# A change to a kernel

A Trainium2 kernel in raw Bass. Each change is traced through the code before it is run; then its result is given, and at the end why.

## The inputs

From the reference program:

~~~python
kernel_name = 'mk_macaron_d1_jaxref_r8_a9ba8a'
_drawn_inputs = setup_inputs
def setup_inputs(seed: int=0):
    np.random.seed(seed)
    _w = jnp.asarray
    def _L0_attn_setup():
        import jax, jax.numpy as jnp
        import numpy as np
        NUM_HEADS = 16
        key = jax.random.key(seed)
        x = jax.random.normal(key, (4, 256, 128), dtype=jnp.float32)
        return {'x': x}
    _L0_attn_in = _L0_attn_setup()
    def _L0_ffn_setup():
        import jax, jax.numpy as jnp
        import numpy as np
        D_MODEL = 128
        NUM_EXPERTS = 8
        TOP_K = 2
        B, S = (4, 256)
        key = jax.random.key(seed)
        ks = jax.random.split(key, 7)
        scale_in = 1.0 / np.sqrt(D_MODEL)
        scale_hid = 1.0 / np.sqrt(2 * D_MODEL)
        return {'x': jax.random.normal(ks[0], (B, S, D_MODEL), dtype=jnp.float32), 'Wg': jax.random.normal(ks[1], (D_MODEL, NUM_EXPERTS), dtype=jnp.float32) * scale_in, 'bg': jnp.zeros((NUM_EXPERTS,), dtype=jnp.float32), 'W1': jax.random.normal(ks[2], (NUM_EXPERTS, D_MODEL, 2 * D_MODEL), dtype=jnp.float32) * scale_in, 'b1': jnp.zeros((NUM_EXPERTS, 2 * D_MODEL), dtype=jnp.float32), 'W2': jax.random.normal(ks[3], (NUM_EXPERTS, 2 * D_MODEL, D_MODEL), dtype=jnp.float32) * scale_hid, 'b2': jnp.zeros((NUM_EXPERTS, D_MODEL), dtype=jnp.float32)}
    _L0_ffn_in = _L0_ffn_setup()
    _d = {'L0_attn_x': _L0_attn_in['x'], 'L0_ffn_Wg': _L0_ffn_in['Wg'], 'L0_ffn_bg': _L0_ffn_in['bg'], 'L0_ffn_W1': _L0_ffn_in['W1'], 'L0_ffn_b1': _L0_ffn_in['b1'], 'L0_ffn_W2': _L0_ffn_in['W2'], 'L0_ffn_b2': _L0_ffn_in['b2']}
    _x0 = _d['L0_attn_x']
    _d['L0_attn_x'] = jax.random.normal(jax.random.fold_in(jax.random.key(seed), 1), (16, 512, 128), dtype=_x0.dtype)
    del _x0
    return _d
def setup_inputs(seed=0):
    import zlib
    import numpy as np
    out = dict(_drawn_inputs(seed))
    spreads = {'L0_ffn_bg': (0.0, 0.1), 'L0_ffn_b1': (0.0, 0.1), 'L0_ffn_b2': (0.0, 0.1)}
    factors = {}
    for name, (base, spread) in spreads.items():
        noise = np.random.default_rng([zlib.crc32(name.encode()), seed]).standard_normal(out[name].shape)
        drawn = base * np.exp(spread * noise) if base else spread * noise
        out[name] = jnp.asarray(drawn.astype(out[name].dtype))
    for name, factor in factors.items():
        out[name] = (out[name] * factor).astype(out[name].dtype)
    return out
~~~

## The kernel

This version passes the check below. Parts that the changes do not touch are left out, as marked.

~~~python
from contextlib import ExitStack
import concourse.bass as bass
import numpy as np
from concourse import mybir
P = 128
S, T, D = 16, 512, 128
J = T // P
E, F = 8, 256
C = F // P
TOPK = 2
AHEAD = 2
SMALL = 4
CHUNKS = 4
PAIR = E // CHUNKS
H, HD = 16, 8
Q = 4
G = H // Q
W = P // Q
UNITS = J * 2
RING = 6
SIDES = 2
EPS = 1e-5
CENTRED = float(T)
# ... lines 24 to 31 stand in the diff
WHOLE = S - NJOBS[0]
JOBS = WHOLE + S - NJOBS[1]
PLACES = {"f_": JOBS - WHOLE, "a_": 2, "r_": 4}
SORTED = sum(NJOBS)
TILES = 2 * MOST + E - 1
TILE0 = 0, 2 * NJOBS[0] + E - 1, 2 * SORTED + 2 * (E - 1)
REGION = MOST * T + T
ROWS = E * REGION
# ... lines 40 to 53 stand in the diff
ADDED = {(0, 3): 8, (0, 4): 9, (0, 7): 10, (1, 0): 11, (1, 3): 12, (1, 4): 13, (1, 7): 14, (2, 0): 15,
         (2, 3): 16, (2, 4): 17, (2, 7): 18, (3, 0): 19, (3, 3): 20, (3, 4): 21}
# ... lines 56 to 94 left out
def sorted_seq(q):
    return WHOLE + q if q < GROUP[1] else q - GROUP[1]
def group_of(q):
    return int(q >= GROUP[1])
# ... lines 99 to 106 left out
def uses(n):
    return len([k for k in range(n + 1) if side(k) == side(n)])
# ... lines 109 to 117 stand in the diff
def route_place(q):
    return q % PLACES["r_"]
def gate_row_place(n):
    return 1 if n == WHOLE else side(n)
def leg(n):
    return sum(n >= pause * UNITS for pause in PAUSES)
def early_base(q):
    return q
def early_at(n):
    return {early_base(q): q for q in range(EARLY)}.get(n)
def rows_slot(q):
    return 2 + q % 3 if q < EARLY else (q - EARLY) % XNS
# ... lines 130 to 133 left out
def build(nc, x_in, wg_in, bg_in, w1_rows, b1_in, w2_rows, b2_in, const_in, gates_dram, sorted_rows, tile_rows, out):
    with ExitStack() as ctx:
# ... lines 136 to 182 left out
        after = sb("after", [P, J])
# ... lines 184 to 189 left out
        slot = sb("slot", [P, XNS, TOPK, J], I32)
        home = sb("home", [P, SORTED, TOPK, J], I32)
# ... lines 192 to 194 left out
        gates = sb("gates_sorted", [P, SORTED, TOPK, J])
# ... lines 196 to 200 left out
        skip = sb("skip", [P, E])
        row = sb("row", [P, 2, TILES], I32)
# ... lines 203 to 209 stand in the diff
        jumped, rowf, needed, which, whichf = [
            scratch[:, 2 * TILES * E + E * MOST + k * TILES:2 * TILES * E + E * MOST + (k + 1) * TILES] for k in range(5)]
        upto = scratch[:, TILES * E:TILES * E + E * E].rearrange("p (e f) -> p e f", e=E)
        tile_rows_in = found[:, :, :, :, :].rearrange("p u k j d -> p (u k) (j d)")
# ... lines 214 to 219 left out
        pairs = cent[:, :, :].rearrange("p j d -> p (j d)"), square[:, :, :].rearrange("p h i -> p (h i)")
        shift, homef = pairs[1][:, 0:SLOTS], pairs[1][:, SLOTS:2 * SLOTS]
        ahead, before = [pairs[0][:, k * J * E * E:(k + 1) * J * E * E].rearrange("p (j e f) -> p j e f", j=J, e=E) for k in range(2)]
# ... lines 223 to 227 left out
        probs = sb("probs", [P, 4, 2, T])
        wide = sb("wide", [P, E * T])
# ... lines 230 to 284 left out
 a_turned a_operands a_scores a_probs a_mixed a_copied a_back a_recip a_normed a_added""".split()
        sm = {n: sem(n) for n in names}
        x_in_sems = sems("x_loaded", 7)
# ... lines 288 to 297 left out
        xs_in = x_in.rearrange("s (p j) d -> p s (j d)", j=J)
        xs_out = out.rearrange("s (p j) d -> p s (j d)", j=J)
# ... lines 300 to 306 stand in the diff
            return a <= t < b
        def tiles_stored(eng, t):
# ... lines 309 to 311 left out
        def _(sp):
            def load(s, n):
                sp.dma_start(X[:, s * J * D:(s + n) * J * D].rearrange("p (s c) -> p s c", s=n), xs_in[:, s:s + n]).then_inc(x_loaded(s), 16)
            def clear_tails(y):
                sp.wait_ge(sm["g_zrow"], y + 1)
                for e in range(E):
                    at = nc.sync.value_load(zrow[0:1, y, e:e + 1], min_val=0, max_val=ROWS - 2 * T)
                    sp.dma_start(sorted_rows[y][bass.ds(at, 2 * T), :].rearrange("(p a j) d -> p a (j d)", p=P, j=1),
                                 zeros[:, :].unsqueeze(1).to_broadcast([P, 2 * J, D])).then_inc(tail_cleared[y], 16)
            def load_tile(t):
                y = tiles_of(t)
                if t in TILE0:
                    sp.wait_ge(sm["g_row"], y + 1)
                    sp.wait_ge(tail_cleared[y], 16 * E)
                    for q in range(GROUP[y], GROUP[y + 1]):
                        sp.wait_ge(sent[q % XNS], 16 * TOPK * J * (q // XNS + 1))
# ... lines 328 to 330 left out
                sp.dma_start(tile_rows_in[:, t % 3, :],
                             sorted_rows[y][bass.ds(at, T), :].rearrange("(p j) d -> p (j d)", j=J)).then_inc(tile_in[t % 3], 16)
            def store_tile(t):
                sp.wait_ge(sm["t_out"], t + 1)
                at = tile_at(t) * T
                sp.dma_start(tile_rows[tiles_of(t)][at:at + T, :].rearrange("(p j) d -> p (j d)", j=J), tile_out[:, t % 2, :]).then_inc(tile_stored[t % 2], 16)
# ... lines 337 to 339 left out
            def store_whole(n):
                sp.wait_ge(sm["f_added"], n + 1)
                store(seq_of(n))
            def store_sorted(q):
                sp.wait_ge(sm["c_added"], q + 1)
                store(sorted_seq(q))
            def store_gates(n):
                sp.wait_ge(sm["f_gate_rows"], n + 1)
                sp.dma_start(gates_dram[side(n)].rearrange("e (j p) -> (e j) p", j=J), gate_rows[:, gate_row_place(n), :]).then_inc(sm["f_gates_stored"], 16)
            def spread_part(n, e):
                u = side(n)
                if e == 0:
                    sp.wait_ge(sm["f_gates_stored"], 16 * (n + 1))
                sp.dma_start(gates_on_all[u][:, e:e + AHEAD, :], gates_dram[u:u + 1, e:e + AHEAD, :].to_broadcast(
                    [P, AHEAD, T])).then_inc(gates_ahead[u] if e == 0 else gates_rest[u], 16)
# ... lines 355 to 372 left out
            def load_last(q):
                at = slice(q * PAIR, (q + 1) * PAIR)
                sp.dma_start(W1_last[:, at, :], w1_rows.rearrange("e d f -> d e f")[P - 1:P, at].to_broadcast([P, PAIR, F])).then_inc(w1_in[q], 16)
# ... lines 376 to 381 left out
            sp.wait_ge(sm["set_up"], 1)
            sp.dma_start(WG[0:P - 1, 0:E], wg_in[0:P - 1, :]).then_inc(sm["small_in"], 16)
# ... lines 384 to 386 left out
            load(1, 1)
# ... lines 388 to 390 left out
            load_w2(3)
            load(2, 2)
# ... lines 393 to 408 stand in the diff
            clear_tails(1)
            sync_stream(TILE0[1], TILE0[2], second_stream)
            for q in range(3):
                store_sorted(GROUP[1] + q)
            sp.wait_ge(sm["a_turned"], S * G)
            for e in range(0, E, AHEAD):
                spread_part(WHOLE, e)
            for n in range(WHOLE + 1, JOBS):
                sp.wait_ge(sm["f_scaled"], (n - 1) * E)
                spread_gates(n)
                if n >= WHOLE + 2:
                    sp.wait_ge(sm["f_scaled"], n * E - 1)
                    store_whole(n - 2)
                    for k in range(2):
                        sp.wait_ge(sm["f_scaled"], n * E + 1 + k)
                        store_sorted(GROUP[1] + 2 * (n - WHOLE) - 1 + k)
            for k in range(3):
                sp.wait_ge(sm["f_scaled"], (JOBS - 1) * E + 3 + k)
# ... lines 427 to 429 left out
            for h in range(2):
                sp.wait_ge(sm["f_added"], JOBS + h)
# ... lines 432 to 434 left out
            sp.wait_ge(sm["stored"], 16 * (S + 1))
# ... lines 436 to 462 left out
        def norm_pool(pool, a, n, u):
            pool.wait_ge(sm[a + "mean"], n + 1)
            nc.gpsimd.tensor_tensor(vare[a][:, u, :], moments[a][:, u, :, 1], each(EPSILON), ALU.add).then_inc(sm[a + "vare"], 1)
            if a in offset:
                nc.gpsimd.tensor_tensor(less[a][:, u, :], moments[a][:, u, :, 0], each(MINUS_ONE), ALU.mult).then_inc(sm[a + "vare"], 1)
                pool.wait_ge(sm[a + "vare"], 2 * n + 2)
            else:
                pool.wait_ge(sm[a + "vare"], n + 1)
            nc.gpsimd.tensor_tensor(rstd[a][:, u, :], vare[a][:, u, :], each(MINUS_HALF), ALU.pow).then_inc(sm[a + "rstd"], 1)
            if a in offset:
                pool.wait_ge(sm[a + "rstd"], 2 * n + 1)
                nc.gpsimd.tensor_tensor(offset[a][:, u, :], less[a][:, u, :], rstd[a][:, u, :], ALU.mult).then_inc(sm[a + "rstd"], 1)
        def rows_bank(n):
            return MISC if n == WHOLE else PREP
        def ffn_turn(pe, n):
# ... lines 478 to 483 left out
            elif n == WHOLE + 1:
                pe.wait_ge(sm["a_copied"], S * G // SIDES)
# ... lines 486 to 495 left out
        def ffn_logits(pe, n):
# ... lines 497 to 500 left out
            if n == WHOLE + 1:
                pe.wait_ge(sm["a_normed"], S * G // SIDES)
# ... lines 503 to 509 left out
        def ffn_turn_gates(pe, n):
            pe.wait_ge(sm["f_gate"], n + 1)
            pe.wait_ge(sm["f_lg"], n + 1)
            if n < WHOLE and early_at(n - 2) is not None:
                pe.wait_ge(sm["r_lg"], early_at(n - 2) + 1)
            if n < WHOLE and early_at(n - 3) is not None:
                pe.wait_ge(sm["r_pos"], early_at(n - 3) + 1)
# ... lines 517 to 519 left out
        def ffn_back(pe, n):
# ... lines 521 to 523 left out
            if early_at(n) is not None:
                pe.wait_ge(sm["r_xnT"], early_at(n) + 1)
# ... lines 526 to 528 left out
        def ffn_hidden(pe, m):
            n, e, u = m // E, m % E, side(m // E)
            if m < E:
                pe.wait_ge(sm["w1_low"], m // PAIR + 1)
# ... lines 533 to 535 left out
            for c in range(C):
                at = slice(c * P, (c + 1) * P)
                o = ps[:, hidden_bank(m, c), :]
                if m in (WHOLE * E, WHOLE * E + 1):
                    pe.wait_ge(sm["a_probs"], S * G * UNITS - 2 + m % 2)
# ... lines 541 to 545 left out
        def ffn_expert(pe, m):
            e = m % E
            o = ps[:, output_bank(m), :]
            if m == WHOLE * E:
                pe.wait_ge(sm["a_probs"], S * G * UNITS)
            reached(pe, sm["f_scaled"], m - 1)
            if m < E:
                pe.wait_ge(sm["w2_low"], m // PAIR + 1)
# ... lines 554 to 563 left out
        def early_tensor(pe, n, e):
# ... lines 565 to 570 left out
            if e == 1 and early_at(n - 2) is not None:
                pe.wait_ge(sm["f_lg"], min(n + 2, WHOLE))
                if early_at(n - 1) is not None:
                    pe.wait_ge(sm["r_lg"], early_at(n - 1) + 1)
# ... lines 575 to 690 left out
        def first_half_of_w1(act, q):
            act.wait_ge(sm["w1_shifted"], q + 1)
# ... lines 693 to 695 left out
        def second_half_of_w1(dve, q):
            dve.wait_ge(sm["w1_high"], q + 1)
            nc.vector.tensor_tensor(pair(weights, q)[:, :, 1, :], pair(W1s, q), pair(weights, q)[:, :, 0, :].bitcast(F32),
                                    ALU.subtract).then_inc(sm["w1_low"], 1)
# ... lines 700 to 702 left out
        def second_half_of_w2(pool, q):
            pool.wait_ge(sm["w2_high"], q + 1)
            nc.gpsimd.tensor_tensor(pair(weights, q)[:, :, 3, :], pair(W2, q), pair(weights, q)[:, :, 2, :].bitcast(F32),
                                    ALU.subtract).then_inc(sm["w2_low"], 1)
# ... lines 707 to 740 left out
        def ffn_stats(dve, n):
            if n < WHOLE:
                dve.wait_ge(x_loaded(seq_of(n)), 16)
            else:
                dve.wait_ge(sm["a_added"], (seq_of(n) + 1) * G // SIDES)
# ... lines 746 to 749 left out
        def ffn_norm_rows(dve, n):
            if n in (WHOLE, WHOLE + 1):
                q = max(k for k in range(SORTED) if rows_slot(k) == side(n))
                dve.wait_ge(sent[q % XNS], 16 * TOPK * J * (q // XNS + 1))
# ... lines 754 to 765 left out
        def last_add(dve, h):
            dve.wait_ge(sm["f_back"], JOBS + h)
            x = tokens(seq_of(JOBS - 1), h * J // 2, J // 2)
            nc.vector.tensor_tensor(x, x, ps[:, (PREP, TURN)[h], 0:T // 2], ALU.add).then_inc(sm["f_added"], 1)
# ... lines 770 to 778 left out
        def ffn_vector(dve, first, last):
# ... lines 780 to 786 left out
            def scale(m):
                n, e = m // E, m % E
                u = side(n)
                if e == 0:
                    if n == 0:
                        dve.wait_ge(sm["b2_set"], 1)
                    if n == WHOLE:
                        dve.wait_ge(sm["a_mixed"], S * G * J)
# ... lines 795 to 800 left out
                if e == AHEAD:
                    dve.wait_ge(gates_rest[u], 16 * (E // AHEAD - 1) * uses(n))
# ... lines 803 to 826 left out
            for n in range(first, last):
                for e in range(E):
# ... lines 829 to 868 left out
                    if n == WHOLE - 1:
# ... lines 870 to 872 left out
                            attn_low_rows(dve, 0)
                        if e == 3:
# ... lines 875 to 880 stand in the diff
                        at = ADDED[n - WHOLE, e]
                        add_half(dve, GROUP[1] + at // TOPK, at % TOPK)
            if last < JOBS:
                scale(last * E - 1)
            else:
# ... lines 886 to 888 left out
                for h in range(2):
                    at = slice(h * T // 2, (h + 1) * T // 2)
# ... lines 891 to 914 left out
        def ffn_copy_logits(act, n):
            act.wait_ge(sm["f_logits"], n + 1)
            reached(act, sm["f_logits_turned"], n)
            if n == WHOLE + 1:
                act.wait_ge(sm["a_added"], S * G // SIDES)
# ... lines 920 to 930 left out
        def ffn_copy_gates(act, n):
            act.wait_ge(sm["f_gturned"], n + 1)
            reached(act, sm["f_gates_stored"], 16 * n)
            if n == WHOLE:
                act.wait_ge(sm["a_scores"], PAUSES[1] * UNITS)
# ... lines 936 to 1009 left out
        def ffn_gpsimd(pool, first, last):
# ... lines 1011 to 1015 left out
            if first == 0:
                norm_pool(pool, "f_", 0, place(0))
                second_half_of_w2(pool, 0)
                pool.wait_ge(sm["w1_shifted"], 2)
# ... lines 1020 to 1048 left out
        def route_stats(dve, q):
            if q < GROUP[1]:
                dve.wait_ge(x_loaded(sorted_seq(q)), 16)
            else:
                dve.wait_ge(sm["a_added"], (sorted_seq(q) + 1) * G // SIDES)
            norm_stats(dve, "r_", sorted_seq(q), q, route_place(q))
        def route_rows(dve, q):
            other = before_in_slot(q)
            if other is not None:
                dve.wait_ge(sent[other % XNS], 16 * TOPK * J * (other // XNS + 1))
            norm_rows(dve, "r_", sorted_seq(q), q, route_place(q), q % 2, lambda rows, u, j: (xn[:, rows_slot(q), j, 0:D - 1], rows[:, 0:D - 1]),
                      [("f_turned", WHOLE)] if q >= EARLY else [])
        def route_turn(pe, q):
            pe.wait_ge(sm["r_xn"], q + 1)
            for j in range(J):
                ins = nc.tensor.transpose(ps[:, PREP if q < EARLY else MISC, j * P:(j + 1) * P], xn[:, rows_slot(q), j, :], ident)
            ins.then_inc(sm["r_turned"], 1)
        def route_logits(pe, q):
            pe.wait_ge(sm["r_xnT"], q + 1)
            for j in range(J):
                ins = nc.tensor.matmul(logits_ps[:, j, :], xnT[:, j * P:(j + 1) * P], WG[:, 0:E], start=True, stop=True)
            ins.then_inc(sm["r_logits"], 1)
        def route_counts(pe, q):
            u = q % 2
            pe.wait_ge(sm["r_taken"], q + 1)
            pe.wait_ge(sm["r_cleared"], group_of(q) + 1)
            nc.tensor.matmul(pos_ps, below16[:, :], taken[:, u, 1:1 + J, :], start=True, stop=False)
            for j in range(J):
                ins = nc.tensor.matmul(pos_ps[:, j:J, :], ones16[:, :],
                                       taken[:, u, j:j + 1, :].to_broadcast([P, J - j, E]),
                                       start=False, stop=(j == J - 1))
            ins.then_inc(sm["r_counted"], 1)
        def group_base(pe, y):
            last = GROUP[y + 1] - 1
            pe.wait_ge(sm["r_run"], last)
            nc.tensor.matmul(count_ps, ones16[:, :], taken[:, last % 2, 0, :], start=True, stop=True).then_inc(sm["g_base"], 1)
# ... lines 1085 to 1088 left out
        def tensor_stream(pe, a, b, at_slot):
            def turn(t):
                pe.wait_ge(tile_in[t % 3], 16 * (t // 3 + 1))
                if t == a:
                    pe.wait_ge(sm["a_probs"], PAUSES[tiles_of(a)] * UNITS - 2)
# ... lines 1094 to 1098 left out
            def hidden(t):
# ... lines 1100 to 1103 left out
                for c in range(C):
                    at = slice(c * P, (c + 1) * P)
                    o = ps[:, tile_bank(t, c), :]
                    if t in (a, a + 1):
                        pe.wait_ge(sm["a_probs"], PAUSES[tiles_of(a)] * UNITS - 1 + t - a)
# ... lines 1109 to 1142 left out
        def route_copy_rows(dve, q):
            dve.wait_ge(sm["r_turned"], q + 1)
            reached(dve, sm["r_logits"], q)
            dve.wait_ge(sm["f_logits"], WHOLE)
            nc.vector.tensor_copy(xnT[:, :], ps[:, MISC, :]).then_inc(sm["r_xnT"], 1)
        def route_copy_logits(dve, q):
            dve.wait_ge(sm["r_logits"], q + 1)
            nc.vector.tensor_copy(rlg[:, :, :], logits_ps).then_inc(sm["r_lg"], 1)
        def route_rank(dve, q, parts=range(3)):
            u = q % 2
            def column(t):
                return t[:, :].unsqueeze(2).to_broadcast([P, J, E])
            if 0 in parts:
                dve.wait_ge(sm["r_lg"], q + 1)
                nc.vector.tensor_reduce(rtop[:, :], rlg[:, :, :], AX.X, ALU.max).then_inc(sm["r_ranked"], 1)
                dve.wait_ge(sm["r_ranked"], 11 * q + 1)
                nc.vector.tensor_tensor(alike[:, :, :], rlg[:, :, :], column(rtop), ALU.is_equal).then_inc(sm["r_ranked"], 1)
                dve.wait_ge(sm["r_ranked"], 11 * q + 2)
                nc.vector.tensor_tensor(cand[:, :, :], alike[:, :, :], backward, ALU.mult).then_inc(sm["r_ranked"], 1)
                dve.wait_ge(sm["r_ranked"], 11 * q + 3)
                nc.vector.tensor_reduce(best[:, :], cand[:, :, :], AX.X, ALU.max).then_inc(sm["r_ranked"], 1)
            if 1 in parts:
                dve.wait_ge(sm["r_ranked"], 11 * q + 4)
                nc.vector.tensor_tensor(pick[:, u, 0, :, :], backward, column(best), ALU.is_equal).then_inc(sm["r_ranked"], 1)
                dve.wait_ge(sm["r_ranked"], 11 * q + 5)
                nc.vector.scalar_tensor_tensor(rest[:, :, :], pick[:, u, 0, :, :], LOW, rlg[:, :, :], ALU.mult, ALU.add).then_inc(sm["r_ranked"], 1)
                dve.wait_ge(sm["r_ranked"], 11 * q + 6)
                nc.vector.tensor_reduce(after[:, :], rest[:, :, :], AX.X, ALU.max).then_inc(sm["r_ranked"], 1)
                dve.wait_ge(sm["r_ranked"], 11 * q + 7)
                nc.vector.tensor_tensor(diff[:, :], after[:, :], rtop[:, :], ALU.subtract).then_inc(sm["r_diff"], 1)
                nc.vector.tensor_tensor(alike[:, :, :], rest[:, :, :], column(after), ALU.is_equal).then_inc(sm["r_ranked"], 1)
            if 2 in parts:
                dve.wait_ge(sm["r_ranked"], 11 * q + 8)
                nc.vector.tensor_tensor(cand[:, :, :], alike[:, :, :], backward, ALU.mult).then_inc(sm["r_ranked"], 1)
                dve.wait_ge(sm["r_ranked"], 11 * q + 9)
                nc.vector.tensor_reduce(best[:, :], cand[:, :, :], AX.X, ALU.max).then_inc(sm["r_ranked"], 1)
                dve.wait_ge(sm["r_ranked"], 11 * q + 10)
                nc.vector.tensor_tensor(pick[:, u, 1, :, :], backward, column(best), ALU.is_equal).then_inc(sm["r_ranked"], 1)
                dve.wait_ge(sm["r_ranked"], 11 * q + 11)
                nc.vector.tensor_tensor(taken[:, u, 1:1 + J, :], pick[:, u, 0, :, :], pick[:, u, 1, :, :], ALU.add).then_inc(sm["r_taken"], 1)
                dve.wait_ge(sm["r_taken"], q + 1)
                reached(dve, sm["r_counted"], q)
                with nc.allow_low_precision(reason="whole numbers of at most MOST * J, exact in 16 bits"):
                    nc.vector.tensor_reduce(taken[:, 1 - u, 0, :], taken[:, u, :, :].rearrange("p j e -> p e j"), AX.X, ALU.add).then_inc(sm["r_run"], 1)
        def route_slots(dve, q):
            u = q % 2
            dve.wait_ge(sm["r_counted"], q + 1)
            start = K[:, START:START + E].unsqueeze(1).to_broadcast([P, J, E])
            nc.vector.tensor_tensor(pos[:, :, :], pos_ps, start, ALU.add).then_inc(sm["r_pos"], 1)
            dve.wait_ge(sm["r_pos"], q + 1)
            for k in range(TOPK):
                ins = nc.vector.tensor_tensor(prod[:, k, :, :], pick[:, u, k, :, :], pos[:, :, :], ALU.mult)
            ins.then_inc(sm["r_placed"], 1)
            dve.wait_ge(sm["r_placed"], 2 * q + 1)
            nc.vector.tensor_reduce(slotf[:, q - GROUP[group_of(q)], :, :], prod[:, :, :, :], AX.X, ALU.add).then_inc(sm["r_placed"], 1)
            dve.wait_ge(sm["r_placed"], 2 * q + 2)
            nc.vector.tensor_copy(slot[:, q % XNS, :, :], slotf[:, q - GROUP[group_of(q)], :, :]).then_inc(sm["r_slot"], 1)
        def route_gates(dve, q):
            u = q % 2
            dve.wait_ge(sm["r_exp"], q + 1)
            nc.vector.tensor_scalar(den[:, :], second[:, u, :], 1.0, None, ALU.add).then_inc(sm["r_weighed"], 1)
            dve.wait_ge(sm["r_weighed"], 2 * q + 1)
            nc.vector.reciprocal(rinv[:, :], den[:, :]).then_inc(sm["r_weighed"], 1)
            dve.wait_ge(sm["r_weighed"], 2 * q + 2)
            nc.vector.tensor_scalar(gates[:, q, 0, :], rinv[:, :], 0.5, None, ALU.mult).then_inc(sm["r_gate_one"], 1)
            nc.vector.scalar_tensor_tensor(gates[:, q, 1, :], second[:, u, :], 0.5, rinv[:, :], ALU.mult, ALU.mult).then_inc(sm["r_gates"], 1)
        def group_start(dve, y):
            reached(dve, sm["g_total"], y)
            nc.vector.memset(taken[:, GROUP[y] % 2, 0, :], 0.0).then_inc(sm["r_cleared"], 1)
        def group_tails(dve, y):
            dve.wait_ge(sm["g_base"], y + 1)
            nc.vector.tensor_tensor(zrowf[:, :], count_ps, K[:, START:START + E], ALU.add).then_inc(sm["g_zrowf"], 1)
            dve.wait_ge(sm["g_zrowf"], y + 1)
            nc.vector.tensor_copy(zrow[:, y, :], zrowf[:, :]).then_inc(sm["g_zrow"], 1)
# ... lines 1217 to 1219 left out
        def group_tiles(dve, y):
# ... lines 1221 to 1228 left out
            nc.vector.tensor_scalar(skip[:, :], need[:, :], -float(T), float(REGION), ALU.mult, ALU.add).then_inc(sm["g_placed"], 1)
# ... lines 1230 to 1249 left out
            dve.wait_ge(sm["g_placed"], 16 * y + 12)
            nc.vector.tensor_tensor(row[:, y, :], rowf[:, :], needed[:, :], ALU.mult).then_inc(sm["g_row"], 1)
# ... lines 1252 to 1258 stand in the diff
                                        K[:, START + 1:START + E].unsqueeze(1).to_broadcast([P, n, E - 1]), ALU.is_ge).then_inc(sm["g_placed"], 1)
            if step == 1:
# ... lines 1261 to 1266 left out
            if step == 3:
# ... lines 1268 to 1270 left out
                nc.vector.tensor_copy(home[:, GROUP[y]:GROUP[y + 1], :, :].rearrange("p n k j -> p (n k j)"), homef[:, 0:n]).then_inc(sm["g_home"], 1)
        def combine_half(dve, q, k):
            s, u = sorted_seq(q), q % 2
            if k == 0:
                dve.wait_ge(gathered[u], 16 * TOPK * J * (q // 2 + 1))
# ... lines 1276 to 1283 left out
        def scale_half(act, q, k):
            u = q % 2
            if k == 0:
                act.wait_ge(gathered[u], 16 * TOPK * J * (q // 2 + 1))
# ... lines 1288 to 1292 left out
        def add_half(dve, q, k):
            s = sorted_seq(q)
            dve.wait_ge(sm["c_scaled"], (q - GROUP[1] - len(COMBINED)) * TOPK + k + 1)
# ... lines 1296 to 1324 left out
        def route_second(act, q):
            act.wait_ge(sm["r_diff"], q + 1)
            reached(act, sm["r_gates"], q - 1)
            nc.scalar.activation(second[:, q % 2, :], diff[:, :], ACT.Exp).then_inc(sm["r_exp"], 1)
# ... lines 1329 to 1368 left out
        def send(pool, q, n):
            if n == 0:
                pool.wait_ge(sm["r_slot"], q + 1)
                if q + 1 in GROUP:
                    pool.wait_ge(tail_cleared[group_of(q)], 16 * E)
            k, j = n // J, n % J
            nc.gpsimd.indirect_dma_start(sorted_rows[group_of(q)], bass.IndirectOffsetOnAxis(ap=slot[:, q % XNS, k, j:j + 1], axis=0),
                                         xn[:, rows_slot(q), j, :], None).then_inc(sent[q % XNS], 16)
        def collect(pool, q, n):
            if n == 0:
                pool.wait_ge(sm["g_home"], group_of(q) + 1)
# ... lines 1380 to 1403 left out
        def attn_scores(pe, n):
            g, j, half = n // UNITS, n % UNITS // 2, n % 2
            if n % UNITS == 0:
                pe.wait_ge(sm["a_operands"], g + 1)
# ... lines 1408 to 1422 left out
        def attn_mix(pe, g, j):
# ... lines 1424 to 1427 left out
            if g in PAUSES and j == 0:
                pe.wait_ge(sm["t_out"], TILE0[PAUSES.index(g) + 1])
            if sd == 0 and j == 0:
                reached(pe, sm["a_copied"], g // SIDES)
            pe.wait_ge(sm["a_probs"], g * UNITS + 2 * j + 2)
            for q in range(Q):
                ins = nc.tensor.matmul(ps[q * W:(q + 1) * W, MIX, :], value[:, s % 2, sd, j, m, q, :],
                                       ring[ring_at(g * UNITS + 2 * j + q // 2)][:, q % 2, :],
                                       start=(sd == 0 and j == 0), stop=(sd == SIDES - 1 and j == J - 1))
            ins.then_inc(sm["a_mixed"], 1)
        def attn_last_back(pe, b):
            if b < S * G:
                pe.wait_ge(sm["a_operands"], b + 1)
            else:
                pe.wait_ge(sm["a_operands"], b)
            attn_back(pe, b // SIDES - 1)
# ... lines 1444 to 1450 stand in the diff
                        attn_mix(pe, 0, 0)
                    if n + 2 < b * UNITS:
                        attn_scores(pe, n + 2)
                    if k % 2 == 0 and n >= max(a * UNITS + 2, 4):
                        attn_mix(pe, (n - 2) // UNITS, (n - 2) % UNITS // 2)
                    if n == 2:
                        ffn_back(pe, WHOLE - 1)
                    if k == (4 if g == 0 else 0) and g + 1 < S * G:
                        if g == 0:
                            pe.wait_ge(sm["f_added"], WHOLE)
# ... lines 1461 to 1509 stand in the diff
        def attn_norm_rows(dve, s):
# ... lines 1511 to 1547 left out
        def attn_operands(dve, g):
# ... lines 1549 to 1552 left out
            nc.vector.tensor_copy(kq[:, g % 2, :, :].rearrange("p k t -> p (k t)"), misc16[:, :]).then_inc(sm["a_operands"], 1)
        def attn_first_operands(act):
            act.wait_ge(sm["a_turned"], 1)
            act.wait_ge(sm["f_gates_stored"], 16 * WHOLE)
            nc.scalar.activation(kq[:, 0, :, :].rearrange("p k t -> p (k t)"), misc16[:, :], ACT.Copy).then_inc(sm["a_operands"], 1)
# ... lines 1558 to 1561 left out
        def attn_finish(dve, m):
            s, half = m * SIDES // G, m % (G // SIDES)
# ... lines 1564 to 1577 left out
            for sd in range(SIDES):
                at = (half * SIDES + sd) * Q * HD
                ins = nc.vector.tensor_tensor(rows[:, :, at:at + Q * HD], rows[:, :, at:at + Q * HD],
                                              normed[:, sd, :, :].rearrange("p (j q) i -> p j (q i)", j=J), ALU.add)
            ins.then_inc(sm["a_added"], 1)
# ... lines 1583 to 1596 stand in the diff
                if g % SIDES == 0 and g > a:
# ... lines 1598 to 1607 stand in the diff
                    if WHOLE <= s + 1:
# ... lines 1609 to 1620 stand in the diff
                    attn_low_rows(dve, s + 1)
                if g % SIDES == 0 and g > a:
                    attn_finish(dve, g // SIDES - 1)
                if hg == 1 and more:
                    attn_centre(dve, s + 1)
                if hg == 2 and more:
# ... lines 1627 to 1643 stand in the diff
                    route_rank(dve, job)
                if hg == 3 and WHOLE <= s + 2 < S:
                    combine_half(dve, s + 2 - WHOLE, 0)
                    combine_half(dve, s + 2 - WHOLE, 1)
                if (s, hg) in COMBINED:
                    combine_half(dve, GROUP[1] + COMBINED[s, hg], 0)
                    combine_half(dve, GROUP[1] + COMBINED[s, hg], 1)
        def attn_scalar(act, a, b):
            for n in range(a * UNITS, b * UNITS):
                s = n // (G * UNITS)
# ... lines 1654 to 1656 left out
                for y in range(2):
                    if n == PAUSES[y] * UNITS + 4:
# ... lines 1659 to 1670 stand in the diff
            pool.wait_ge(sm["a_cleared"], 1)
            nc.gpsimd.memset(rows16[:, 0, :, 3 * HD:3 * HD + 1], UNIT).then_inc(sm["a_cleared"], 1)
# ... lines 1673 to 1677 left out
        def attn_values(pool, s):
            pool.wait_ge(sm["a_xn"], s + 1)
            reached(pool, sm["a_mixed"], (s - 1) * G * J)
            for sd in range(SIDES):
                at = sd * (HD + 1)
                rows = xna[:, :, :].rearrange("p j (m r c) -> p (j m) r c", m=G // SIDES, r=SIDES)[:, :, sd, :]
                ins = nc.gpsimd.tensor_copy(
                    value[:, s % 2, sd, :, :, :, at:at + HD].rearrange("p j m q i -> p (j m) q i"),
# ... lines 1686 to 1721 stand in the diff
                if q == 0 and i in (0, 1, 2, 3, 5, 7, 9, 11):
                    paced(i)
                    collect(pool, 0, i if i < 4 else i // 2 + 2)
                if 0 < q < NJOBS[0] and i % 2 == 1 and i < 12:
                    paced(i)
                    collect(pool, q, i // 2 + 2)
                if 0 <= q < NJOBS[0] - 1 and i in (13, 15):
                    paced(i)
                    collect(pool, q + 1, i // 2 - 6)
                if s in COLLECTED:
                    paced(i)
# ... lines 1733 to 1736 left out
        def _(pool):
# ... lines 1738 to 1752 left out
            for q in range(GROUP[1], GROUP[1] + EXTRA):
                for n in range(TOPK * J):
                    pool.wait_ge(sm["t_low"], min(C * (STEPPED * (q - GROUP[1]) + 7) + n, C * TILE0[1]))
# ... lines 1756 to 1764 left out
        def _(pe):
            def first_stream(i):
# ... lines 1767 to 1770 left out
                if extra_at(i, 0) is not None:
                    pe.wait_ge(sm["a_normed"], PAUSES[0] // SIDES)
                    pe.wait_ge(sm["r_pos"], extra_at(i, 0))
# ... lines 1774 to 1916 left out
~~~

## The check

Each version is built for the chip and then run in the instruction-level simulator with its race detector on. The run must end, and the outputs must be finite and agree with the reference within bounds. A version can fail by a data race, a semaphore race, a deadlock, NaN or inf, wrong values, a read of memory that it has not written, or a refusal by the build. The simulator fills memory that was never written with NaN and refuses most reads of bytes that still belong to an earlier tile.

## Change 1, to the kernel above

~~~diff
--- before.py
+++ after.py
@@ -24,8 +24,8 @@
 SCORE = 1.0 / CENTRED ** 2
 UNIT = 4096.0
 SHIFT = 50.0
-NJOBS = 9, 12
-EXTRA = 4
+NJOBS = 10, 12
+EXTRA = 3
 STEPPED = 5
 MOST = max(NJOBS)
 GROUP = 0, NJOBS[0], sum(NJOBS)
@@ -40,14 +40,12 @@
 SLOTS = MOST * TOPK * J
 XNS = 5
 LOW = -3.0e38
-EARLY = 5
-LAST = NJOBS[0] - EARLY - 1, 12
-RUSH = LAST[0] + 1, LAST[1] + 1
+EARLY = WHOLE - 2
+RUSH = WHOLE - 3, 13
 TILED = WHOLE - 2
 PAUSES = G * (RUSH[0] + 1), G * (RUSH[1] + 1)
 PACE = 2, 4, 7, 8, 10, 12, 13, 16, 17, 20, 22, 24, 26, 27, 30, 32
 LAST_PACE = 2, 3, 5, 6, 8, 9, 11, 12, 14, 15, 17, 18, 20, 21, 23, 24
-LAST_SENDS = 2, 4, 6, 8, 10, 12, 14, 16
 COLLECTED = {14: (1, 1, 1, 1, 1, 1, 1, 2) * 2, 15: (1, 1, 1, 1, 1, 1, 1, 2) * 2}
 COMBINED = {(14, 2): 0, (15, 0): 1, (15, 2): 2, (15, 3): 3}
 COLLECTS = [(2, 2, 2, 2, 2, 2, 2, 2)] * 3 + [(2, 2, 2, 2, 2, 2, 0, 0)]
@@ -109,9 +107,9 @@
 def before_on_side(n):
     return max([k for k in range(n) if side(k) == side(n)], default=-1)
 def job_at(s):
-    return s + EARLY if 0 <= s < RUSH[0] else s - TILED + GROUP[1] + EXTRA if TILED <= s < RUSH[1] else None
-def late(s):
-    return s >= TILED
+    return s - TILED + GROUP[1] + EXTRA if TILED <= s < RUSH[1] else None
+def two_at(s):
+    return (EARLY + 2 * s, EARLY + 2 * s + 1) if 0 <= s < RUSH[0] else None
 def extra_at(i, step):
     x, odd = divmod(i - 1 - step, STEPPED)
     return GROUP[1] + x if odd == 0 and 0 <= x < EXTRA else None
@@ -203,7 +201,7 @@
         expert_of = sb("expert_of", [P, 2, TILES], I32)
         chosen = sb("chosen", [P, 3, 4, F], F32R)
         found = sb("found", [P, 2, TOPK, J, D])
-        scratch = found[:, 1, :, :, :].rearrange("p k j d -> p (k j d)")
+        scratch = found[:, 0, :, :, :].rearrange("p k j d -> p (k j d)")
         past = scratch[:, 0:TILES * E].rearrange("p (t e) -> p t e", e=E)
         jump = scratch[:, TILES * E:2 * TILES * E].rearrange("p (t e) -> p t e", e=E)
         over = scratch[:, 2 * TILES * E:2 * TILES * E + E * MOST].rearrange("p (e n) -> p e n", e=E)
@@ -300,7 +298,7 @@
         def tokens(s, j=0, n=J):
             return X[:, bass.ds((s * J + j) * D, n * D)]
         def x_loaded(s):
-            return x_in_sems[{0: 0, 1: 1, 2: 2, 3: 2, 4: 3, 5: 3, 6: 3, 7: 4}.get(s, 3 + s // 4)]
+            return x_in_sems[{0: 0, 1: 1, 2: 2, 3: 2, 4: 3, 5: 3, 6: 4}.get(s, 5 + s // 11)]
         def stream(a, b):
             return range(a - 2, b + 2)
         def in_stream(t, a, b):
@@ -393,16 +391,16 @@
             load(WHOLE, 1)
             store_gates(0)
             for e in range(0, E, AHEAD):
-                sp.wait_ge(sm["w1_shifted"], CHUNKS if e else CHUNKS // 2)
+                if e < E // 2:
+                    sp.wait_ge(sm["w1_low"], (e + AHEAD) * T // (PAIR * F))
+                else:
+                    sp.wait_ge(sm["w2_low"], (e + AHEAD - E // 2) * T // (PAIR * F))
                 spread_part(0, e)
             for n in range(1, WHOLE):
-                if n == 1:
-                    sp.wait_ge(sm["w1_low"], CHUNKS)
-                    sp.wait_ge(sm["w2_low"], CHUNKS)
                 reached(sp, sm["f_scaled"], (n - 1) * E)
                 spread_gates(n)
                 if n < 4:
-                    load(*((8, 4), (4, 3), (12, 4))[n - 1])
+                    load(*((7, 4), (4, 2), (11, 5))[n - 1])
             sp.wait_ge(sm["set_up"], 3)
             clear_tails(0)
             sync_stream(0, TILE0[1], nothing)
@@ -875,6 +873,7 @@
                             attn_shift(dve, 0)
                         if e == 7:
                             route_stats(dve, EARLY)
+                            route_stats(dve, EARLY + 1)
                     if n < WHOLE:
                         early_vector(dve, n, e)
                     if (n - WHOLE, e) in ADDED:
@@ -1252,7 +1251,7 @@
         def group_homes(dve, y, step):
             n = NJOBS[y] * TOPK * J
             slots = slotf[:, 0:NJOBS[y], :, :].rearrange("p n k j -> p (n k j)")
-            room = probs[:, 0, :, :].rearrange("p o t -> p (o t)") if y else pairs[0]
+            room = probs[:, 0, :, :].rearrange("p o t -> p (o t)")
             beyond = room[:, 0:n * (E - 1)].rearrange("p (n e) -> p n e", e=E - 1)
             if step == 0:
                 nc.vector.tensor_tensor(beyond, slots.unsqueeze(2).to_broadcast([P, n, E - 1]),
@@ -1444,7 +1443,7 @@
         def attn_tensor(pe, a, b):
             for g in range(a, b):
                 s, hg = g // G, g % G
-                job, earlier = job_at(s), job_at(s - 1)
+                job, earlier, two, two_earlier = job_at(s), job_at(s - 1), two_at(s), two_at(s - 1)
                 for k in range(UNITS):
                     n = g * UNITS + k
                     if n == 0:
@@ -1461,49 +1460,63 @@
                         reached(pe, sm["a_normed"], (g - 1) // SIDES)
                         if hg == 0 and earlier is not None:
                             pe.wait_ge(sm["r_pos"], earlier + 1)
+                        if hg == 0 and two_earlier is not None:
+                            pe.wait_ge(sm["r_pos"], two_earlier[1] + 1)
                         if g == PAUSES[0]:
                             pe.wait_ge(sm["r_pos"], GROUP[1] + EXTRA)
                         if g == PAUSES[1]:
                             pe.wait_ge(sm["f_xl"], WHOLE + 1)
-                        if hg == 1 + int(late(s)) and job is not None:
+                        if hg == 1 and two is not None:
+                            pe.wait_ge(sm["r_xnT"], two[0] + 1)
+                        if hg == 2 and two is not None:
+                            pe.wait_ge(sm["r_xnT"], two[1] + 1)
+                        elif hg == 2 and job is not None:
                             pe.wait_ge(sm["r_xnT"], job + 1)
-                        if hg == 2 and job is not None and not late(s):
-                            pe.wait_ge(sm["r_lg"], job + 1)
                         elif hg == 2 and s + 1 < S:
                             pe.wait_ge(sm["a_cent"], s + 2)
                         attn_turn(pe, g + 1)
-                    if k == 2 and hg == 0 and s in LAST:
+                    if k == 2 and hg == 0 and s == RUSH[1] - 1:
                         pe.wait_ge(sm["a_operands"], g + 2)
-                        group_base(pe, LAST.index(s))
+                        group_base(pe, 1)
                     if k == 2 and hg == 0 and s in RUSH:
                         pe.wait_ge(sm["a_operands"], g + 2)
                         group_total(pe, RUSH.index(s))
-                    if k == 2 and hg == 2 and job is not None and late(s):
+                    if k == 2 and hg == 1 and two is not None:
                         pe.wait_ge(sm["a_operands"], g + 2)
-                        route_logits(pe, job)
+                        route_logits(pe, two[0])
+                    if k == 2 and hg == 2 and (two is not None or job is not None):
+                        pe.wait_ge(sm["a_operands"], g + 2)
+                        route_logits(pe, job if two is None else two[1])
+                    if k == 2 and hg == 3 and two is not None:
+                        pe.wait_ge(sm["a_operands"], g + 2)
+                        route_counts(pe, two[0])
+                        if s == RUSH[0] - 1:
+                            group_base(pe, 0)
                     if k == 4 and g % SIDES == 0 and g > a:
-                        if hg == 2 and job is not None and late(s):
-                            pe.wait_ge(sm["r_lg"], job + 1)
+                        if hg == 2 and (two is not None or job is not None):
+                            pe.wait_ge(sm["r_lg"], (job if two is None else two[1]) + 1)
                         if g + 1 < S * G:
                             pe.wait_ge(sm["a_operands"], g + 2)
-                        if hg == 0 and s in LAST:
-                            pe.wait_ge(sm["g_zrowf"], LAST.index(s) + 1)
+                        if hg == 0 and s == RUSH[1] - 1:
+                            pe.wait_ge(sm["g_zrowf"], 2)
                         if hg == 0 and s in RUSH:
                             pe.wait_ge(sm["g_count"], RUSH.index(s) + 1)
                         attn_back(pe, g // SIDES - 1)
                     if k == 4 and hg == 1 and s + 1 < S:
                         pe.wait_ge(sm["a_operands"], g + 2)
+                        if two is not None:
+                            pe.wait_ge(sm["r_lg"], two[0] + 1)
                         attn_means(pe, s + 1)
-                    if k == 6 and hg == 0 and job is not None and not late(s):
+                    if k == 6 and hg == 0 and two is not None:
                         pe.wait_ge(sm["a_operands"], g + 2)
                         reached(pe, sm["a_normed"], g // SIDES)
-                        route_turn(pe, job)
-                    if k == 6 and hg == 1 and job is not None:
+                        route_turn(pe, two[0])
+                    if k == 6 and hg == 1 and (two is not None or job is not None):
                         pe.wait_ge(sm["a_cent"], s + 2)
-                        if late(s):
-                            route_turn(pe, job)
-                        else:
-                            route_logits(pe, job)
+                        route_turn(pe, job if two is None else two[1])
+                    if k == 6 and hg == 3 and two is not None:
+                        pe.wait_ge(sm["r_pos"], two[0] + 1)
+                        route_counts(pe, two[1])
                     if k == 6 and hg == 3 and job is not None:
                         pe.wait_ge(sm["a_operands"], g + 2)
                         route_counts(pe, job)
@@ -1583,14 +1596,14 @@
         def attn_vector(dve, a, b):
             for g in range(a, b):
                 s, hg = g // G, g % G
-                job, earlier = job_at(s), job_at(s - 1)
+                job, earlier, two, two_earlier = job_at(s), job_at(s - 1), two_at(s), two_at(s - 1)
                 more = s + 1 < S
                 if hg == 0 and earlier is not None:
                     route_slots(dve, earlier)
-                if hg == 1 and job is not None and not late(s):
-                    route_copy_rows(dve, job)
-                if hg == 2 and job is not None and not late(s):
-                    route_copy_logits(dve, job)
+                if hg == 0 and two_earlier is not None:
+                    route_slots(dve, two_earlier[1])
+                if hg == 1 and two is not None:
+                    route_copy_rows(dve, two[0])
                 if g == 0:
                     norm_stats(dve, "a_", 1, 1, 1)
                     ffn_add(dve, WHOLE - 1)
@@ -1598,10 +1611,14 @@
                     attn_copy(dve, g // SIDES - 1)
                 if g + 1 < S * G:
                     attn_operands(dve, g + 1)
-                if hg == 2 and job is not None and late(s):
+                if hg == 1 and two is not None:
+                    route_copy_logits(dve, two[0])
+                if hg == 2 and two is not None:
+                    route_copy_logits(dve, two[1])
+                if hg == 2 and job is not None:
                     route_copy_logits(dve, job)
-                if hg == 0 and s in LAST:
-                    group_tails(dve, LAST.index(s))
+                if hg == 0 and s == RUSH[1] - 1:
+                    group_tails(dve, 1)
                 if hg == 0 and s in RUSH:
                     group_counts(dve, RUSH.index(s))
                 if hg == 0 and more:
@@ -1609,12 +1626,13 @@
                         dve.wait_ge(sm["c_added"], s + 2 - WHOLE)
                     if s > 0:
                         norm_stats(dve, "a_", s + 1, s + 1, (s + 1) % 2)
-                if hg == 0 and job is not None and not late(s):
-                    route_rows(dve, job)
+                if hg == 0 and two is not None:
+                    route_rows(dve, two[0])
+                    route_rows(dve, two[1])
                 if hg == 1 and more:
                     attn_norm_rows(dve, s + 1)
                     attn_sum(dve, s + 1)
-                if hg == 1 and job is not None and late(s):
+                if hg == 1 and job is not None:
                     route_rows(dve, job)
                 if hg == 2 and more:
                     attn_high_rows(dve, s + 1)
@@ -1627,17 +1645,30 @@
                     attn_shift(dve, s + 1)
                 if hg == 0 and s in RUSH:
                     group_tiles(dve, RUSH.index(s))
-                if hg == 1 and job is not None and late(s):
+                if hg == 1 and two_earlier is not None:
+                    route_gates(dve, two_earlier[1])
+                if hg == 1 and two is not None:
+                    route_rank(dve, two[0], (0, 1))
+                    route_copy_rows(dve, two[1])
+                if hg == 2 and two is not None:
+                    route_rank(dve, two[0], (2,))
+                if hg == 1 and job is not None:
                     route_copy_rows(dve, job)
                 if hg == 1 and earlier is not None:
                     route_gates(dve, earlier)
-                if hg == 0 and job is not None and late(s):
+                if hg == 0 and job is not None:
                     route_stats(dve, job)
-                if hg == 1 and s + 1 < RUSH[0]:
-                    route_stats(dve, job_at(s + 1))
-                if s == TILED - 1 and hg > 0:
-                    for x in {1: (0, 1), 2: (2,), 3: (3,)}[hg]:
-                        route_stats(dve, GROUP[1] + x)
+                if hg == 3 and two is not None:
+                    route_gates(dve, two[0])
+                    if s == RUSH[0] - 1:
+                        group_tails(dve, 0)
+                    route_slots(dve, two[0])
+                    route_rank(dve, two[1])
+                    if s + 1 < RUSH[0]:
+                        route_stats(dve, two_at(s + 1)[0])
+                        route_stats(dve, two_at(s + 1)[1])
+                if s == TILED - 1 and 0 < hg <= EXTRA:
+                    route_stats(dve, GROUP[1] + hg - 1)
                 if s == S - 1 and hg == 1:
                     ffn_stats(dve, WHOLE + 2)
                 if hg == 3 and job is not None:
@@ -1659,12 +1690,16 @@
                         act.wait_ge(sm["t_back"], TILE0[y + 1])
                     if n == PAUSES[y] * UNITS + 5:
                         tiles_stored(act, TILE0[y + 1])
-                if n == PAUSES[1] * UNITS:
-                    act.wait_ge(sm["g_home"], 2)
+                    if n == PAUSES[y] * UNITS:
+                        act.wait_ge(sm["g_home"], y + 1)
                 reached(act, sm["a_mixed"], max((n - RING) // 2 + 1, PAUSES[leg(n) - 1] * J if leg(n) else 0))
                 nc.scalar.activation(ring[ring_at(n)], ps[:, score_banks(n), :], ACT.Exp, scale=SCORE).then_inc(sm["a_probs"], 1)
                 if n % (G * UNITS) == 2 and job_at(s - 1) is not None:
                     route_second(act, job_at(s - 1))
+                if n % (G * UNITS) == 2 and two_at(s - 1) is not None:
+                    route_second(act, two_at(s - 1)[1])
+                if n % (G * UNITS) == 20 and two_at(s) is not None:
+                    route_second(act, two_at(s)[0])
         def attn_clear_rows(pool):
             pool.wait_ge(sm["f_scaled"], WHOLE * E - E)
             nc.gpsimd.memset(rows16[:, :, :, 3 * HD:], 0.0).then_inc(sm["a_cleared"], 1)
@@ -1686,36 +1721,37 @@
                     rows.rearrange("p a (q i) -> p a q i", i=HD))
             ins.then_inc(sm["a_value"], 1)
         def attn_gpsimd(pool, s, half):
-            job, earlier = job_at(s), job_at(s - 1)
+            job, earlier, two_earlier = job_at(s), job_at(s - 1), two_at(s - 1)
             if s == 0:
                 earlier = early_at(WHOLE - 3)
             more = s + 1 < S
             q = s + 2 - WHOLE
             first = s * G * UNITS
             def paced(i):
-                pool.wait_ge(sm["a_probs"], first + (LAST_PACE if s == RUSH[1] else PACE)[i])
+                pool.wait_ge(sm["a_probs"], first + (LAST_PACE if s in RUSH else PACE)[i])
             for i in range(8 * half, 8 * half + 8):
                 if s == 0 and i == 0:
                     norm_pool(pool, "r_", EARLY, route_place(EARLY))
+                    norm_pool(pool, "r_", EARLY + 1, route_place(EARLY + 1))
                 if i == 2 and more:
                     norm_pool(pool, "a_", s + 1, (s + 1) % 2)
-                if i == 4 and job is not None and late(s):
+                if i == 4 and job is not None:
                     norm_pool(pool, "r_", job, route_place(job))
                 if i == 7 and more:
                     attn_square_rows(pool, s + 1)
                 if i == 9 and more:
                     attn_values(pool, s + 1)
-                if i == 14 and s + 1 < RUSH[0]:
-                    norm_pool(pool, "r_", job_at(s + 1), route_place(job_at(s + 1)))
-                if s == TILED - 1 and i in (9, 10, 12, 15):
-                    extra = GROUP[1] + (9, 10, 12, 15).index(i)
+                if i == 15 and two_at(s + 1) is not None:
+                    for after in two_at(s + 1):
+                        norm_pool(pool, "r_", after, route_place(after))
+                if s == TILED - 1 and i in (9, 12, 15):
+                    extra = GROUP[1] + (9, 12, 15).index(i)
                     norm_pool(pool, "r_", extra, route_place(extra))
                 if s == S - 1 and i == 10:
                     norm_pool(pool, "f_", WHOLE + 2, place(WHOLE + 2))
-                if s == RUSH[0]:
-                    if half == 0:
-                        pool.wait_ge(sm["a_probs"], first + LAST_SENDS[i])
-                        send(pool, earlier, i)
+                if two_earlier is not None:
+                    paced(i)
+                    send(pool, two_earlier[i // (TOPK * J)], i % (TOPK * J))
                 elif earlier is not None and (i % 2 == 0 if s < RUSH[1] else i in (0, 2, 4, 6, 8, 10, 12, 13)):
                     paced(i)
                     send(pool, earlier, (i + 1) // 2)
~~~

### Trace

1. Inventory, in diff order.
- Constants: `NJOBS` 10, 12; `EXTRA` 3. `EARLY`, `RUSH` rewritten; `LAST`, `LAST_SENDS` removed.
- `job_at` covers only late jobs; `two_at` gives two jobs per sequence.
- `scratch` moves to `found[:, 0]`.
- `x_loaded` map and the `load` triples.
- SP waits before `spread_part(0, e)`; the two n == 1 waits go.
- Second early `route_stats`.
- `group_homes` room moves from `pairs[0]` to `probs` for y = 0.
- PE, DVE, ACT and Pool schedules: MISC users, `r_*` semaphores, `rlg`, `diff`, `taken`, `slot`, `sent`, pacing.

2. Numbers. WHOLE = 6, JOBS = 10, SORTED = 22, MOST = 12, TILES = 31, TILE0 = 0, 27, 58. EARLY = 4, RUSH = 3, 13, TILED = 4, PAUSES = 16, 56. Early jobs are 0..3; `two_at(0..2)` gives (4,5), (6,7), (8,9); extras are 10, 11, 12; `job_at(4)` = 13 and `job_at(12)` = 21. Every job occurs once. `combine_half(s + 2 - WHOLE)` runs for s = 4..13, q = 0..9, matching group 0.

3. Loads: 0, 1, (2,3), 6, (7..10), (4,5), (11..15). The map gives 0, 1, 2, 4, 5, 3, 6: seven semaphores, one load each. Seqs 10 and 11 for `route_stats(4)` and `(5)` are covered by semaphores 5 and 6. Closed.

4. Room in `group_homes`. n = 10 * 2 * 4 = 80, times 7 = 560 floats. `pairs[0]` holds 512, so the move is needed; one `probs` place holds 1024. Can ACT overwrite it early? `if n == PAUSES[y] * UNITS: act.wait_ge(sm["g_home"], y + 1)` now holds the first write of each leg, for y = 0 too. The caller of `group_homes`, and what orders it behind the last `attn_mix`, are left out; group 1 used this room already.

5. `scratch`. It spans 2*248 + 96 + 155 = 747 floats, across both k halves. `group_tiles(1)` runs at s = 13, when q = 9 is gathered into `found[:, 1]` (9 is odd) and q = 8 was combined at s = 12 hg 3. `found[:, 0]` is the free half; staying on 1 would have raced. For group 0 the first tile load waits `g_row`, and `row` is the last write of `group_tiles`, so tile places 0 and 1 are not overwritten under it. Job 10 later gathers into half 0, after `g_row`.

6. Spread waits. Gates of e, e+1 cover floats up to (e+2)*512; a weight pair is 512 floats. The waits are `w1_low` 2, 4 and `w2_low` 2, 4, all within CHUNKS = 4. For n = 1 the removed waits are implied, since SP has already waited for both at 4, and `w1_low` follows `w1_high`, which follows `w1_shifted`. Could this lock? `scale(2)` waits all of `gates_rest`, so all `w1_low` and `w2_low` must come without it. The places of `second_half_of_w1` and `second_half_of_w2` after pair 0, and `side`, are left out. This stays open, with no printed line that shows a cycle.

7. MISC on PE, taking the routed banks as sharing it, at s = 1 (jobs 6, 7).
- hg 0 k 0: turn waits `r_pos` 6. k 4: back. k 6: `route_turn(6)` after `a_operands` and `a_normed`.
- hg 1 k 0: turn waits `r_xnT` 7. k 2: `route_logits(6)` after `a_operands`. k 4: means wait `r_lg` 7. k 6: `route_turn(7)` after `a_cent`.
- hg 2 k 0: turn waits `r_xnT` 8. k 2: `route_logits(7)`. k 4: back waits `r_lg` 8.
- hg 3 k 2: `route_counts(6)`. k 6: waits `r_pos` 7, then `route_counts(7)`. The next turn waits `r_pos` 8.
Each reader is awaited before the next writer. The `elif` that skips `a_cent` at hg 2 is covered by k 6 of hg 1.

8. Collision at s = 2 hg 3: `route_counts(8)` is followed at once by `group_base(0)`. Can DVE read `pos_ps` meanwhile? DVE calls `group_tails(0)`, which waits `g_base`, before `route_slots(8)`. The Trainium skill's PSUM page makes an engine read beside a TensorE write in one bank and quadrant an error; this order avoids it. PE then waits `r_pos` 9 before `route_counts(9)`.

9. Does `group_base` read the right sum? It waits `r_run` 9, jobs 0..8, and reads `taken[:, 1, 0]`, written by `route_rank(8)` (u = 0). `route_rank(9)` writes `taken[:, 1, 1:]` and then `taken[:, 0, 0]` after `reached(r_counted, 9)`. `group_start(1)` clears place 0 after `g_total`. Correct.

10. Split rank. Part 0 makes 4 increments of `r_ranked`, part 1 makes 4, part 2 makes 3: 11. Parts 0 and 1 of job 6 finish at hg 1, before `route_copy_logits(7)` overwrites `rlg` at hg 2; part 2 uses `alike`, `cand`, `best`, `pick`, not `rlg`. `diff`: ACT reads job 6 at unit 20; `route_gates(6)` waits `r_exp` 7 before `route_rank(7)` writes `diff`. ACT reads job 7 at unit 2 of s = 2, and `route_gates(7)` precedes `route_rank(8)`. `r_exp` rises in job order.

11. Waits in a circle at hg 1? DVE's `route_copy_rows(7)` waits PE k 6, which waits `a_cent`; `attn_centre` stands earlier in the same DVE pass. At hg 3, `route_slots(6)` waits PE k 2, which needs `r_taken` 7 from hg 2. PE k 6 needs `r_taken` 8 from `route_rank(7)`, which needs only the earlier count. ACT at unit 20 needs `r_diff` from hg 1. No cycle.

12. Row slots. `rows_slot`: 0..3 give 2, 3, 4, 2; 4..9 give 0, 1, 2, 3, 4, 0. `route_rows(9)` at s = 2 waits `sent[4]` 128; job 4 was sent at s = 1, i 0..7. `sent[2]`: `route_rows(8)` waits job 2's count, while job 7 is sent from i = 8 of s = 2 at unit 17. Can job 7's increments meet that wait? Unit 17 needs operands that DVE makes after `route_rows(8)`, so no. `slot[:, 2]` is rewritten by `route_slots(7)` just before that wait; job 2's sends were issued on Pool ahead of `norm_pool` of jobs 6 and 7, whose result DVE has consumed. Issue order is not completion, so whether the offset read counts as finished there is a small open point; the earlier constants had the same spacing.

13. Places mod 4: jobs 4, 5 take 0, 1; 6, 7 take 2, 3; 8, 9 take 0, 1; 10, 11, 12 take 2, 3, 0. Each is rewritten after its old job's rows are made. Pool's i = 15 norms wait for means made at DVE hg 3, and no DVE line there waits on them.

14. Pool at s = 3 sends 8 and 9 at `LAST_PACE`; `send(9, 0)` waits `tail_cleared[0]`, since 10 is in GROUP. `group_tails(0)` ran at s = 2. Extras norm at i 9, 12, 15 against stats at hg 1, 2, 3, with seqs 0..2 already added. `home` and `gates` each grow by 32 bytes per partition.

15. Weighing. The riskiest access is `group_base(0)` beside `pos_ps`, closed by `group_tails` standing before `route_slots`. The remaining risk is the stricter spread waits of step 6 and the left-out order around `probs` in step 4. No printed line leads to a failure, so the forecast is a pass.

Verdict before the run: it passes the check (chance of passing: 74 in 100).

### Result

The version passed the check. It also gave the right result on a Trainium2 chip.

## Why change 1 passed

A near version failed with a data race:

~~~text
RaceCondition: Single-core race (core 0)
WRITE(wide) without proper synchronization with prior op READ(wide) which is DVE instruction #43, but this WRITE is only synchronized with DVE instructions through #30. The current op is SDMA packets on HWDGE queue of SP (qSPDynamicHW) engines 0,1,2,3,4,5,6,7,8,9,10,11,12,13,14,15 (#15 on engine 0).
Prior Instruction I-15796 : DVE TensorTensor wait:S[w1_high]>=3 out=[dt.float32r@weights_set+4352:[[8192, 128], [1024, 2], [1, 256]]] in=[dt.float32@wide_set+1024:[[4096, 128], [1, 512]], dt.float32@weights_set+4096:[[8192, 128], [1024, 2], [1, 256]]] op=AluOpType.subtract  update:S[w1_low]++1
[cut]
~~~

From that version to this one:

~~~diff
--- before.py
+++ after.py
@@ -392,10 +392,10 @@
             store_gates(0)
             for e in range(0, E, AHEAD):
-                sp.wait_ge(sm["w1_shifted"], CHUNKS if e else CHUNKS // 2)
+                if e < E // 2:
+                    sp.wait_ge(sm["w1_low"], (e + AHEAD) * T // (PAIR * F))
+                else:
+                    sp.wait_ge(sm["w2_low"], (e + AHEAD - E // 2) * T // (PAIR * F))
                 spread_part(0, e)
             for n in range(1, WHOLE):
-                if n == 1:
-                    sp.wait_ge(sm["w1_low"], CHUNKS)
-                    sp.wait_ge(sm["w2_low"], CHUNKS)
                 reached(sp, sm["f_scaled"], (n - 1) * E)
                 spread_gates(n)
~~~

The weakest place is the reuse of `wide`: `spread_part(0, e)` writes gates by DMA over floats that the weight splits still read. The deciding rule is in the message: nothing may leave a DMA write unordered with an earlier read of the same bytes.

In the near version `e = 2` waited only `sm["w1_shifted"]` at 4. The message's prior reader, I-15796, waits `w1_high` at 3, so it is `second_half_of_w1` with q = 2. It reads 512 floats from `wide_set+1024`, and increments `w1_low`. Gates 2 and 3 fill floats 1024 to 2047, so `e = 2` is the likely writer. `w1_shifted` does not count those reads; the write was ordered only through DVE #30.

Here `sm["w1_low"], (e + AHEAD) * T // (PAIR * F)` gives 2 and 4 for e = 0 and 2, and `w2_low` gives 2 and 4 for e = 4 and 6. Each `w1_low` count includes the last W1 pair whose floats are overwritten; the `w2_low` counts do the same for W2 if its pairs fill the upper half of `wide`, a layout that is not printed. The removed n == 1 waits for 4 are therefore already met.

The kernel before change 1 held the old wait and passed; why that wait was enough there is not printed.

The trace in hindsight. The forecast was right. Step 6 decided it: it gave the spans and the counts 2, 4, 2, 4 correctly, but weighed the new waits mainly as a possible lock and never named the overwrite of unread weights that they prevent. Step 15 ranked `group_base(0)` as the riskiest access; the near run points to the spread instead. One clause of step 12 is false: the earlier constants did not have the same spacing. With one job per sequence and `EARLY = 5`, `route_slots(7)` ran at s = 3, and it now runs at s = 2. 

The run settles the possible lock of step 6, and, for the simulator, the `probs` order of step 4 and the offset read of step 12. The chip run gave the right result but does not prove those orders. Steps 4 and 6 rested partly on left-out lines: the caller of `group_homes`, and the places of the weight splits.

To carry over. When a DMA reuses a buffer that compute engines are still splitting, check that its wait counts the last reader of the exact floats it overwrites, not an earlier stage such as `w1_shifted`.
